# A change to a kernel

A Trainium2 kernel in Tile for eight cores. Each change is traced through the code before it is run; then its result is given, and at the end why.

## The inputs

From the reference program:

~~~python
kernel_name = 'mk_sandwich_d1_jaxref_r4_a4320f'
~~~

The reference program's inputs, by name, type and shape, before any split over the cores:

~~~text
L0_attn_x: bfloat16 [4, 1024, 256]
L0_attn_c_attn_w: bfloat16 [768, 256]
L0_attn_c_attn_b: bfloat16 [768]
L0_attn_q2l_w: bfloat16 [32, 16]
L0_attn_q2l_b: bfloat16 [32]
L0_attn_kv2l_w: bfloat16 [32, 16]
L0_attn_kv2l_b: bfloat16 [32]
L0_attn_l2o_w: bfloat16 [16, 32]
L0_attn_l2o_b: bfloat16 [16]
L0_attn_wqk_w: bfloat16 [32, 32]
L0_attn_wqk_b: bfloat16 [32]
L0_attn_cproj_w: bfloat16 [256, 256]
L0_attn_cproj_b: bfloat16 [256]
L0_ffn_w_qkv: bfloat16 [256, 768]
L0_ffn_w_o: bfloat16 [256, 256]
L0_ffn_g1: bfloat16 [256]
L0_ffn_b1: bfloat16 [256]
L0_ffn_wg: bfloat16 [256, 8]
L0_ffn_w1: bfloat16 [8, 256, 1024]
L0_ffn_bb1: bfloat16 [8, 1024]
L0_ffn_w2: bfloat16 [8, 1024, 256]
L0_ffn_bb2: bfloat16 [8, 256]
L0_ffn_g2: bfloat16 [256]
L0_ffn_b2: bfloat16 [256]
~~~

## The kernel

This version passes the check below. Parts that the changes do not touch are left out, as marked.

~~~python
import contextlib
import ml_dtypes
import numpy as np
import concourse.bass as bass
from concourse import mybir
from concourse.kernels.custom_comms.operand import DstId, remote_transfer
from concourse.libnrt import PhysicalAddress, get_dma_mask_from_physical, logical_to_physical_core_id
BF = mybir.dt.bfloat16
F32 = mybir.dt.float32
ACT = mybir.ActivationFunctionType
ALU = mybir.AluOpType
I32 = mybir.dt.int32
AX = mybir.AxisListType
P = 128
NEG = -1.0e30
LIMIT = (60.0 * 4.0) ** 2
def input_shard_spec():
    return {"L0_attn_x": (("core_a", "core_b"), None, None)}
def _consts():
    bf = ml_dtypes.bfloat16
    cols, names, off = [], {}, 0
    def add(name, a):
        nonlocal off
        full = np.zeros((P, a.shape[1]), np.float32)
        full[: a.shape[0]] = a
        names[name] = (off, a.shape[0], a.shape[1])
        off += a.shape[1]
        cols.append(full)
    i = np.arange(P)
    add("ident", np.eye(P))
    add("i32rep", np.tile(np.eye(32), (1, 8)))
# ... lines 32 to 57 left out
    add("i16rep", np.tile(np.eye(16), (1, 8)))
# ... lines 59 to 61 left out
    L, T = 32, 1024
# ... lines 63 to 73 left out
    c4, s4 = np.tile(cos, (4, 1)), np.tile(sin, (4, 1))
    cf = np.concatenate([rotT, kb, c4[:, :512], s4[:, :512], c4[:, 512:], s4[:, 512:]], 1).astype(np.float32)
    return cb, names, ncrit, cf
def _phys(logical, node):
    return logical_to_physical_core_id(logical, node, trn_type="TRN2")
def kernel(tc, ins, outs):
# ... lines 80 to 85 left out
    hh = pid % 2
    V, S, G, PE = nc.vector, nc.scalar, nc.gpsimd, nc.tensor
    mm = PE.matmul
    with contextlib.ExitStack() as st:
        cp = st.enter_context(tc.tile_pool(name="cp", bufs=1))
        wp = st.enter_context(tc.tile_pool(name="wp", bufs=2))
        ptp = st.enter_context(tc.tile_pool(name="ptp", bufs=2))
        ps_s = st.enter_context(tc.tile_pool(name="ps_s", bufs=5, space=bass.MemoryType.PSUM))
        ps_m = st.enter_context(tc.tile_pool(name="ps_m", bufs=2, space=bass.MemoryType.PSUM))
        ps_o = st.enter_context(tc.tile_pool(name="ps_o", bufs=1, space=bass.MemoryType.PSUM))
        def psm(shape, dt=F32, name="m"):
            return ps_m.tile(shape, dt, tag="m", name=name)
        def pss(shape, dt=F32, name="s"):
            return ps_s.tile(shape, dt, tag="s", name=name)
        psr = pss
        def load(shape, src, dt=BF, eng=None, name=None):
            t = cp.tile(shape, dt, name=name)
            (eng or nc.sync).dma_start(out=t[:], in_=src)
            return t
        col = lambda n: ins["L0_attn_" + n].rearrange("(n o) -> n o", o=1)
        xr = ins["L0_attn_x"][0].rearrange("(t p) c -> p t c", p=P)
        cb = cp.tile([P, cb_np.shape[1]], BF, name="cb")
        nc.sync.dma_start(out=cb[:, 0:ncrit], in_=cb_d[:, 0:ncrit])
        q2l = load([32, 16], ins["L0_attn_q2l_w"][:, :], name="q2l", eng=nc.scalar)
        kv2l = load([32, 16], ins["L0_attn_kv2l_w"][:, :], name="kv2l", eng=nc.scalar)
        x_sb = cp.tile([P, 8, 256], BF, name="x_sb")
        nc.sync.dma_start(out=x_sb[:, 0:4, :], in_=xr[:, 0:4, :])
        wqk = load([32, 32], ins["L0_attn_wqk_w"][:, :], name="wqk", eng=nc.scalar)
        C = {k: cb[0:r, o : o + n] for k, (o, r, n) in cnames.items()}
        caw = ins["L0_attn_c_attn_w"].rearrange("(j n) c -> n j c", j=3)
        wn = cp.tile([P, 3, 256], BF, name="wn")
        nc.scalar.dma_start(out=wn[:], in_=caw[bass.ds(hh * 128, 128), :, :])
        cf = cp.tile([P, cf_np.shape[1]], F32, tag="late", name="cf")
        nc.sync.dma_start(out=cf[:, 0:129], in_=cf_d[:, 0:129])
        nc.sync.dma_start(out=cf[:, 129:1153], in_=cf_d[:, 129:1153])
        bqkv = cp.tile([P, 3], BF, name="bqkv")
        cab = ins["L0_attn_c_attn_b"].rearrange("(j n) -> n j", j=3)
        nc.scalar.dma_start(out=bqkv[:], in_=cab[bass.ds(hh * 128, 128), :])
        lb = cp.tile([32, 4], BF, name="lb")
        for j, n in enumerate(("q2l_b", "kv2l_b", "wqk_b")):
            nc.scalar.dma_start(out=lb[:, j : j + 1], in_=col(n))
        l2o = load([16, 32], ins["L0_attn_l2o_w"][:, :], name="l2o", eng=nc.scalar)
        nc.scalar.dma_start(out=lb[0:16, 3:4], in_=col("l2o_b"))
        nc.sync.dma_start(out=x_sb[:, 4:8, :], in_=xr[:, 4:8, :])
        nc.sync.dma_start(out=cb[:, ncrit:], in_=cb_d[:, ncrit:])
        nc.sync.dma_start(out=cf[:, 1153:2177], in_=cf_d[:, 1153:2177])
        tabs = [(cf[:, 129:641], cf[:, 641:1153]), (cf[:, 1153:1665], cf[:, 1665:2177])]
        rotT, kb1 = cf[:, 0:128], cf[:, 128:129]
        cpw = cp.tile([P, 2, 2, 128], BF, name="cpw")
        cproj = ins["L0_attn_cproj_w"].rearrange("(o p) c -> p o c", p=P)
        nc.sync.dma_start(out=cpw[:, :, 0, :], in_=cproj[:, :, bass.ds(hh * 128, 128)])
        nc.sync.dma_start(out=cpw[:, :, 1, :], in_=cproj[:, :, bass.ds((1 - hh) * 128, 128)])
        row = lambda n: ins["L0_" + n].rearrange("(o n) -> o n", o=1).to_broadcast([P, 256])
        vecs = cp.tile([P, 4, 256], BF, name="vecs")
        cpb = load([1, 256], ins["L0_attn_cproj_b"].rearrange("(o n) -> o n", o=1), name="cpb")
        wqkv = ins["L0_ffn_w_qkv"].rearrange("(k p) (j n) -> p k j n", p=P, j=3)
        w2n = cp.tile([P, 2, 3, 128], BF, name="w2n")
        for k in range(2):
            nc.sync.dma_start(out=w2n[:, k], in_=wqkv[:, k, :, bass.ds(hh * 128, 128)])
        wo = cp.tile([P, 2, 256], BF, name="wo")
        nc.sync.dma_start(out=wo[:, 0, :], in_=ins["L0_ffn_w_o"][bass.ds(hh * 128, 128), :])
        nc.sync.dma_start(out=wo[:, 1, :], in_=ins["L0_ffn_w_o"][bass.ds((1 - hh) * 128, 128), :])
        for j, n in enumerate(("g1", "b1", "g2", "b2")):
            nc.sync.dma_start(out=vecs[:, j, :], in_=row("ffn_" + n))
        wg = load([P, 2, 8], ins["L0_ffn_wg"].rearrange("(k p) e -> p k e", p=P), name="wg")
        bb1n = load([64, 128], ins["L0_ffn_bb1"].rearrange("e (f p) -> (e f) p", p=P), name="bb1n")
        bb2 = load([8, 256], ins["L0_ffn_bb2"][:, :], name="bb2")
        w1 = cp.tile([P, 8, 2, 1024], BF, name="w1")
        w2 = cp.tile([P, 8, 8, 256], BF, name="w2")
        for e in range(8):
            nc.sync.dma_start(out=w1[:, e], in_=ins["L0_ffn_w1"][e].rearrange("(k p) f -> p k f", p=P))
            nc.sync.dma_start(out=w2[:, e], in_=ins["L0_ffn_w2"][e].rearrange("(k p) n -> p k n", p=P))
        nhalf = cp.tile([P, 8], F32, name="nhalf")
        G.memset(nhalf[:], -0.5)
        wqkT2 = cp.tile([32, 2, 64], BF, name="wqkT2")
        G.memset(wqkT2[:], 0.0)
        yo1 = [cp.tile([P, 512], BF, name=f"yo1_{c}") for c in range(2)]
        yo2 = [cp.tile([P, 256], BF, name=f"yo2_{c}") for c in range(2)]
        gath = nc.dram_tensor("gath", [2, 4, 512, 256], BF)
# ... lines 165 to 172 left out
        def arms(fn):
            for arm in tc.SwitchCoreId([mybir.EngineType.Pool], n=256):
                fn(arm, arm.logical % 8)
        def send(arm, rank_to, sem, src, dst):
            tgt = _phys(arm.logical - arm.logical % 8 + rank_to, arm.node_id_4)
            mask = get_dma_mask_from_physical(arm.pa.phys, tgt)
            pa = PhysicalAddress.from_phys(tgt)
            tcc.remote_dma_fused(
                [
                    remote_transfer(
                        dst_ids=[DstId(rid=pa.rid, pnc=pa.pnc)],
                        dma_engine_mask=mask,
                        remote_sem=sem.sem,
                        src=src,
                        dst=dst,
                    )
                ]
            )
            return bin(mask).count("1")
        def ln_stats(src_list, pool=False):
            n = len(src_list)
            mv = wp.tile([P, 4, 2], F32, tag="mv", bufs=4, name="mv")
            rs = wp.tile([P, 4], F32, tag="rs", bufs=4, name="rs")
            for i, s in enumerate(src_list):
                bs = wp.tile([P, 6], F32, tag="bs", bufs=4, name="bs")
                V.bn_stats(out=bs[:], in_=s)
                V.bn_aggr(out=mv[:, i, :], in_=bs[:])
            if pool:
                G.tensor_scalar(out=rs[:, 0:n], in0=mv[:, 0:n, 1], scalar1=1e-5, scalar2=None, op0=ALU.add)
                G.tensor_tensor(out=rs[:, 0:n], in0=rs[:, 0:n], in1=nhalf[:, 0:n], op=ALU.pow)
                return mv, rs
            v = wp.tile([P, 4], F32, tag="nv", name="nv")
            u = wp.tile([P, 4], I32, tag="nu", name="nu")
            w = wp.tile([P, 4], F32, tag="nw", name="nw")
            V.tensor_scalar(out=v[:, 0:n], in0=mv[:, 0:n, 1], scalar1=1e-5, scalar2=None, op0=ALU.add)
            V.tensor_scalar(out=u[:, 0:n], in0=v[:, 0:n].bitcast(I32), scalar1=1, scalar2=None, op0=ALU.logical_shift_right)
            V.tensor_scalar(out=w[:, 0:n], in0=mv[:, 0:n, 1], scalar1=1e-5, scalar2=-0.5, op0=ALU.add, op1=ALU.mult)
            V.tensor_scalar(out=rs[:, 0:n].bitcast(I32), in0=u[:, 0:n], scalar1=-1, scalar2=0x5F3759DF, op0=ALU.mult, op1=ALU.add)
            r, v, w = rs[:, 0:n], v[:, 0:n], w[:, 0:n]
            for _ in range(2):
                V.tensor_tensor(out=v, in0=r, in1=r, op=ALU.mult)
                V.tensor_tensor(out=v, in0=v, in1=w, op=ALU.mult)
                V.scalar_tensor_tensor(out=r, in0=v, scalar=1.5, in1=r, op0=ALU.add, op1=ALU.mult)
            return mv, rs
        def norm(dst, src, mv, rs, i, eng=None):
            (eng or V).tensor_scalar(out=dst, in0=src, scalar1=mv[:, i, 0:1], scalar2=rs[:, i : i + 1], op0=ALU.subtract, op1=ALU.mult)
        def trans4(dst, srcs, ps=None):
            t = (ps or psr)([P, 512], BF)
            for i, s in enumerate(srcs):
                PE.transpose(t[:, i * 128 : i * 128 + 128], s, C["ident"])
            V.tensor_copy(out=dst, in_=t[:, 0 : 128 * len(srcs)])
        def transpose_to(dst, src, r, n):
            t = psr([P, P], BF)
            PE.transpose(t[0:n, 0:r], src, C["ident"][0:r, 0:r])
            V.tensor_copy(out=dst, in_=t[0:n, 0:r])
        def rep(src, r, n, k):
            t = cp.tile([r, k, n], BF, name=nc.make_name("rep", add_next_id=True))
            V.tensor_copy(out=t[:], in_=src.unsqueeze(1).to_broadcast([r, k, n]))
            return t
        def blk(lhs, rhs, mask, n, name):
            t = psr([P, 256])
            mm(t[:, 0:n], lhs, rhs, start=True, stop=True)
            o = cp.tile([P, n], BF, name=name)
            V.tensor_tensor(out=o[:], in0=t[:, 0:n], in1=mask, op=ALU.mult)
            return o
        wall = cp.tile([P, 4, 2, 256], BF, tag="wall", name="wall")
        def comb(j, b, n, name):
            o = wall[:, 2 * j] if n == 256 else cp.tile([P, 2, n], BF, name=name)
# ... lines 241 to 251 left out
        f2 = lambda t: t[:].rearrange("p a b -> p (a b)")
# ... lines 253 to 256 left out
        wqkT = cp.tile([32, 32], BF, name="wqkT")
        transpose_to(wqkT[:], wqk[:], 32, 32)
        V.tensor_copy(out=wqkT2[:, :, 0:32], in_=wqkT[:].unsqueeze(1).to_broadcast([32, 2, 32]))
        wqT, wqTr = comb(0, bq, 256, "wqT")
        wkT, wkTr = comb(1, bk, 256, "wkT")
        ba = cp.tile([P, 4], F32, name="ba")
        bb = cp.tile([P, 4], F32, name="bb")
# ... lines 264 to 269 left out
        V.tensor_copy(out=ba[:], in_=t[:, 0:4])
        t = psr([P, 8])
        mm(t[:, 0:4], rotT, ba[:], start=True, stop=True)
        V.tensor_copy(out=bb[:], in_=t[:, 0:4])
        wsp = [blk(C["i32rep"][:, 0:128], f2(wqkT2), C[f"wm{p}"], 128, f"wsp{p}") for p in range(2)]
        qb = cp.tile([P, 1], F32, name="qb")
        t = psr([P, 8])
        mm(t[:, 0:1], C["islot"], lb[:, 2:3], start=True, stop=True)
        V.tensor_copy(out=qb[:], in_=t[:, 0:1])
        q1 = [cp.tile([P, 8, 512], BF, tag=f"q{c}", name=f"q1_{c}") for c in range(2)]
# ... lines 280 to 282 left out
        ka1 = cp.tile([P, 4, 1024], BF, name="ka1")
        va1 = cp.tile([P, 8, 8, 17], BF, name="va1")
        q2 = {}
        k2 = {}
        va2 = cp.tile([P, 8, 8, 17], BF, name="va2")
        xnTs = []
        def norm1(c):
            xn = wp.tile([P, 4, 256], BF, tag="xn", name="xn")
            for i2 in (0, 2):
                mv, rs = ln_stats([x_sb[:, 4 * c + i2 + i, :] for i in range(2)])
                for i in range(2):
                    norm(xn[:, i2 + i, :], x_sb[:, 4 * c + i2 + i, :], mv, rs, i)
            xnT = wp.tile([P, 2, 512], BF, tag="xT", name="xnT")
            for k in range(2):
                trans4(xnT[:, k, :], [xn[:, i, k * 128 : k * 128 + 128] for i in range(4)])
            xnTs.append(xnT)
        def qk1(c, m):
            cs = slice(c * 512, c * 512 + 512)
            xnT = xnTs[c]
            for qk, (wa, wb) in enumerate(((wqT, wqTr), (wkT, wkTr))):
                ts = []
                for w, tab, bias in ((wa, tabs[c][0], ba), (wb, tabs[c][1], bb)):
                    t = pss([P, 512], name="pj")
                    for k in range(2):
                        mm(t[:], w[:, k, m * 128 : m * 128 + 128], xnT[:, k, :], start=(k == 0), stop=(k == 1))
                    tt = wp.tile([P, 512], BF, tag="rt", bufs=3, name="rt")
                    j = 2 * qk + m
                    V.scalar_tensor_tensor(out=tt[:], in0=t[:], scalar=bias[:, j : j + 1], in1=tab, op0=ALU.add, op1=ALU.mult)
                    ts.append(tt)
                for p in range(2):
                    w = wsp[p][:] if qk == 0 else C[f"ks{p}"]
                    t = pss([P, 512], name="pj2")
                    mm(t[:], w, ts[0][:], start=True, stop=False)
                    mm(t[:], w, ts[1][:], start=False, stop=True)
                    if qk:
                        S.activation(out=ka1[:, 2 * m + p, cs], in_=t[:], func=ACT.Identity, bias=kb1)
                    else:
                        for e in range(2):
                            r = slice(64 * e, 64 * e + 64)
                            S.activation(out=q1[c][r, 4 * m + 2 * p + e, :], in_=t[r, :], func=ACT.Identity, bias=qb[r, :])
        def v1(c):
            t = psr([P, 4, 128], name="v1")
            for i in range(4):
                for k in range(2):
                    mm(t[:, i, :], xnTs[c][:, k, i * 128 : i * 128 + 128], wvT[:, k, :], start=(k == 0), stop=(k == 1))
            V.tensor_tensor(
                out=va1[:, 4 * c : 4 * c + 4, :, 0:16],
                in0=t[:].rearrange("p i (h d) -> p i h d", d=16),
                in1=bvb[:].rearrange("p (h d) -> p h d", d=16).unsqueeze(1).to_broadcast([P, 4, 8, 16]),
                op=ALU.add,
            )
        class Attn:
            def __init__(self, q, k, va, scale, shift, ids, mks):
                self.q, self.k, self.va, self.scale = q, k, va, scale
                self.shift, self.ids, self.mks = shift, ids, mks
                self.yr = {}
            def maxima(self, c, hg):
                ng = c + 1
                kk = P // len(self.ids)
                for h2 in range(0, 4, 2):
                    mx = wp.tile([P, 4, 2, 2], F32, tag="mx", name="mx")
                    for i in range(4):
                        for g in range(ng):
                            n = min(512, (4 * c + i + 1) * 128 - 512 * g)
                            tl = []
                            for e in range(2):
                                h = 4 * hg + h2 + e
                                k, b = self.k(h, 0)
                                t = pss([P, 512], name="sr")
                                tl.append((b, t))
                                mm(t[:, 0:n], self.q(c, h, 0)[:, i * 128 : i * 128 + 128], k[:, g * 512 : g * 512 + n], start=True, stop=True, skip_group_check=True)
                            if g == c:
                                for w, mk in zip(self.ids, self.mks):
                                    for b, t in tl:
                                        mm(t[:, n - 128 : n], w[b : b + kk, :], mk[b : b + kk, :], start=False, stop=True, skip_group_check=True)
                            for e, (b, t) in enumerate(tl):
                                V.tensor_reduce(out=mx[:, i, e, g : g + 1], in_=t[:, 0:n], axis=AX.X, op=ALU.max)
                            yield
                    nm = wp.tile([P, 4, 2], BF, tag="nm", name="nm")
                    V.tensor_reduce(out=nm[:], in_=mx[:, :, :, 0:ng], axis=AX.X, op=ALU.max, negate=True)
                    t = pss([2, 512], BF, name="nmT")
                    for i in range(4):
                        PE.transpose(t[:, i * 128 : i * 128 + 128], nm[:, i, :], C["ident"])
                    mr = wp.tile([2, 512], BF, tag="mr", name="mr")
                    V.tensor_copy(out=mr[:], in_=t[:])
                    for e in range(2):
                        nc.sync.dma_start(out=self.shift(c, 4 * hg + h2 + e), in_=mr[e : e + 1, :])
            def probs(self, c, hg):
                va = self.va
                if hg == 0:
                    self.yr[c] = wp.tile([P, 4, 128], BF, tag="yr", name="yr")
                yr = self.yr[c]
                nf = 4 * c
                W = nf * 512 + 1280
                doff = [nf * 512 + o for o in (0, 512, 896, 1152)]
                po = ps_o.tile([P, 4, 4, 17], F32, tag="o", name="po")
                for h2 in range(0, 4, 2):
                    pt = ptp.tile([P, 2, 4 * 512 + 1280], BF, tag="pt", name="pt")
                    off = 0
                    groups = [[(kb, 0)] for kb in range(nf)] + [[(nf, 0)], [(nf + 1, 128)], [(nf + 2, 256), (nf + 3, 384)]]
                    for grp in groups:
                        ts = [pss([P, 512], name="st") for _ in range(2)]
                        w = 0
                        for kb, q0 in grp:
                            n = 512 - q0
                            for e, t in enumerate(ts):
                                h = 4 * hg + h2 + e
                                mm(
                                    t[:, w : w + n],
                                    self.k(h, 1)[0][:, kb * 128 : kb * 128 + 128],
                                    self.q(c, h, 1)[:, q0:512],
                                    start=True,
                                    stop=True,
                                    skip_group_check=True,
                                )
                            w += n
                        for e, t in enumerate(ts):
                            S.activation(out=pt[:, e, off : off + w], in_=t[:, 0:w], func=ACT.Exp, scale=self.scale)
                        off += w
                        yield
                    for j in range(4):
                        d = pt[:, :, doff[j] : doff[j] + 128]
                        G.affine_select(out=d, in_=d, pattern=[[0, 2], [1, 128]], compare_op=ALU.is_ge, fill=0.0, base=0, channel_multiplier=-1)
                    for e in range(2):
                        for i in range(4):
                            for kb in range(nf + i + 1):
                                o = kb * 512 + i * 128 if kb < nf else doff[kb - nf] + (i - (kb - nf)) * 128
                                mm(po[:, i, h2 + e, :], pt[:, e, o : o + 128], va[:, kb, 4 * hg + h2 + e, :], start=(kb == 0), stop=(kb == nf + i))
                rc = wp.tile([P, 4, 4], F32, tag="rc", name="rc")
                V.reciprocal(out=rc[:], in_=po[:, :, :, 16])
                V.tensor_tensor(
                    out=yr[:, :, hg * 64 : hg * 64 + 64].rearrange("p i (h d) -> p i h d", d=16),
                    in0=po[:, :, :, 0:16],
                    in1=rc[:].unsqueeze(3).to_broadcast([P, 4, 4, 16]),
                    op=ALU.mult,
                )
        def shift1(c, h):
            b = 64 * (h % 2) + 32
            return q1[c][b : b + 1, h, :]
        def shift2(c, h):
            b = 32 * (h % 4) + 16
            return q2[c][b : b + 1, h // 4, :]
        rows2 = lambda h, e: slice(32 * (h % 4), 32 * (h % 4) + 16 + e)
        A1 = Attn(
            lambda c, h, e: q1[c][:, h, :], lambda h, e: (ka1[:, h // 2, :], 0), va1,
            float(32.0**-0.5), shift1, [C["ident"]], [C["mask"]],
        )
        A2 = Attn(
            lambda c, h, e: q2[c][rows2(h, e), h // 4, :], lambda h, e: (k2[0][rows2(h, e), h // 4, :], 32 * (h % 4)), va2,
            0.25, shift2, [C[f"id32_{j}"] for j in range(4)], [C[f"mk32_{j}"] for j in range(4)],
        )
        x1o = cp.tile([P, 2, 2, 256], F32, name="x1o")
        late = {}
        squares = {}
        def mid(c):
            cs = slice(c * 512, c * 512 + 512)
            yr = A1.yr[c]
            yT = wp.tile([P, 512], BF, tag="yT", name="yT")
            trans4(yT[:], [yr[:, i, :] for i in range(4)], psm)
            cnt = []
            arms(lambda arm, r: cnt.append(send(arm, r ^ 1, sems[c], yT[:], yo1[c][:])))
            tcc.wait_inc(sems[c], cnt[0], acquire=[yo1[c][:]])
            x1 = wp.tile([P, 4, 256], F32, tag="x1", bufs=1, name="x1")
            xb = wp.tile([P, 4, 256], BF, tag="xn", name="xb")
            zs = []
            for i2 in range(0, 4, 2):
                t = psm([P, 2, 256], name="z")
                for i in range(2):
                    j = slice((i2 + i) * 128, (i2 + i) * 128 + 128)
                    mm(t[:, i, :], yT[:, j], cpT[:, 0, :], start=True, stop=False)
                    mm(t[:, i, :], C["ones"][0:1, :], cpb[:], start=False, stop=False)
                    mm(t[:, i, :], yo1[c][:, j], cpT[:, 1, :], start=False, stop=True)
                    zs.append(t[:, i, :])
            def shifted(mv, rs):
                sh = wp.tile([P, 4], F32, tag="sh", name="sh")
                V.scalar_tensor_tensor(out=sh[:], in0=mv[:, :, 0], scalar=-1.0, in1=rs[:], op0=ALU.mult, op1=ALU.mult)
                return sh
            mv, rs = ln_stats(zs)
            sh = shifted(mv, rs)
            for i in range(4):
                if c == 0:
                    norm(x1[:, i, :], zs[i], mv, rs, i)
                else:
                    S.activation(out=x1[:, i, :], in_=zs[i], func=ACT.Identity, scale=rs[:, i : i + 1], bias=sh[:, i : i + 1])
            for i in range(4):
                V.tensor_tensor(out=x1[:, i, :], in0=x1[:, i, :], in1=x_sb[:, 4 * c + i, :], op=ALU.add)
            mv, rs = ln_stats([x1[:, i, :] for i in range(4)])
            sh = shifted(mv, rs)
            for i in range(4):
                if i % 2 and c == 1:
                    S.activation(out=xb[:, i, :], in_=x1[:, i, :], func=ACT.Identity, scale=rs[:, i : i + 1], bias=sh[:, i : i + 1])
                else:
                    norm(xb[:, i, :], x1[:, i, :], mv, rs, i)
            xT = wp.tile([P, 2, 512], BF, tag="xT", name="xT")
            for k in range(2):
                trans4(xT[:, k, :], [xb[:, i, k * 128 : k * 128 + 128] for i in range(4)], psm)
            sqs = []
            q2[c] = cp.tile([P, 2, 512], BF, tag=f"q{c}", name=f"q2_{c}")
            if c == 0:
                k2[0] = cp.tile([P, 2, 1024], BF, tag="wall", name="ka2")
            for j, dst in ((0, q2[c][:]), (1, k2[0][:, :, cs])):
                sq = wp.tile([P, 2, 512], BF, tag="sq", name="sq")
                sqs.append(sq)
                for m in range(2):
                    t = psm([P, 512], name="q2")
                    for k in range(2):
                        mm(t[:], w2s[:, k, j, 4 * m : 4 * m + 4, :].rearrange("p h d -> p (h d)"), xT[:, k, :], start=(k == 0), stop=(k == 1))
                    if j:
                        V.tensor_scalar(out=dst[:, m, :], in0=t[:], scalar1=kb2[:], scalar2=None, op0=ALU.add)
                    else:
                        V.tensor_copy(out=dst[:, m, :], in_=t[:])
                    S.activation(out=sq[:, m, :], in_=t[:], func=ACT.Square)
            squares[c] = sqs
            t = psm([P, 4, 128], name="v2")
            for i in range(4):
                for k in range(2):
                    mm(t[:, i, :], xT[:, k, i * 128 : i * 128 + 128], w2n[:, k, 2, :], start=(k == 0), stop=(k == 1))
            V.tensor_copy(out=va2[:, 4 * c : 4 * c + 4, :, 0:16], in_=t[:].rearrange("p i (h d) -> p i h d", d=16))
            nc.sync.dma_start(out=x1o[:, c], in_=x1[:, bass.ds(hh * 2, 2), :])
            if c == 0:
                late["hs"] = cp.tile([P, 2, 2, 256], F32, tag="late", name="hs")
            mv, rs = ln_stats([x1o[:, c, i, :] for i in range(2)], pool=True)
            for i in range(2):
                norm(late["hs"][:, c, i, :], x1o[:, c, i, :], mv, rs, i, eng=G)
        nrm = cp.tile([1, 3, 2], F32, name="nrm")
        flag = cp.tile([1, 2], mybir.dt.int32, name="flag")
        def bound(c):
            t = psm([P, 2, 4, 8], name="nq")
            for j, sq in enumerate(squares[c]):
                for i in range(4):
                    for m in range(2):
                        mm(t[:, j, i, 4 * m : 4 * m + 4], sq[:, m, i * 128 : i * 128 + 128], C["hsel"], start=True, stop=True)
            mx = wp.tile([P, 2], BF, tag="bmx", name="bmx")
            V.tensor_reduce(out=mx[:], in_=t[:].rearrange("p j i h -> p j (i h)"), axis=AX.X, op=ALU.max)
            t = psm([1, 2, 128], BF, name="nqT")
            for j in range(2):
                PE.transpose(t[:, j, :], mx[:, j : j + 1], C["ident"])
            V.tensor_reduce(out=nrm[:, c, :], in_=t[:], axis=AX.X, op=ALU.max)
            kx = nrm[:, c, 1:2]
            if c == 1:
                V.tensor_tensor(out=nrm[:, 2, 1:2], in0=nrm[:, 0, 1:2], in1=kx, op=ALU.max)
                kx = nrm[:, 2, 1:2]
            V.tensor_scalar(out=flag[:, c : c + 1], in0=nrm[:, c, 0:1], scalar1=kx, scalar2=LIMIT, op0=ALU.mult, op1=ALU.is_gt)
        def guard(c):
            v = nc.values_load(flag[0:1, c : c + 1], min_val=0, max_val=1)
            with tc.If(v > 0):
                run(A2.maxima(c, 0), A2.maxima(c, 1))
        hT = cp.tile([P, 2, 512], BF, name="hT")
        wt = cp.tile([P, 4, 8], F32, name="wt")
        gates = {}
        def post(c):
            yr = A2.yr[c]
            hs = late["hs"]
            yT = wp.tile([P, 512], BF, tag="yT", name="yT")
            trans4(yT[:], [yr[:, i, :] for i in range(4)], psm)
            cnt = []
            def fn(arm, r):
                o = 256 * (1 - r % 2)
                cnt.append(send(arm, r ^ 1, sems[2 + c], yT[:, o : o + 256], yo2[c][:]))
            arms(fn)
            own = wp.tile([P, 256], BF, tag="own", name="own")
            nc.sync.dma_start(out=own[:], in_=yT[:, bass.ds(hh * 256, 256)])
            tcc.wait_inc(sems[2 + c], cnt[0], acquire=[yo2[c][:]])
            for i in range(2):
                t = psm([P, 512], name="o")
                mm(t[:, 0:256], own[:, i * 128 : i * 128 + 128], wo[:, 0, :], start=True, stop=False)
                mm(t[:, 0:256], yo2[c][:, i * 128 : i * 128 + 128], wo[:, 1, :], start=False, stop=True)
                V.tensor_tensor(out=hs[:, c, i, :], in0=t[:, 0:256], in1=hs[:, c, i, :], op=ALU.add)
            mv, rs = ln_stats([hs[:, c, i, :] for i in range(2)], pool=(c == 1))
            lg = wp.tile([P, 2, 8], F32, tag="lg", name="lg")
            em = wp.tile([P, 2, 8], F32, tag="em", name="em")
            gates[c] = (lg, em)
            for i in range(2):
                h = hs[:, c, i, :]
                norm(h, h, mv, rs, i)
                V.tensor_tensor(out=h, in0=h, in1=vecs[:, 0, :], op=ALU.mult)
                V.tensor_tensor(out=h, in0=h, in1=vecs[:, 1, :], op=ALU.add)
                hb = wp.tile([P, 2, 256], BF, tag="hb", name="hb")
                V.tensor_copy(out=hb[:, 0, :], in_=h)
                V.tensor_tensor(out=hb[:, 1, :], in0=h, in1=hb[:, 0, :], op=ALU.subtract)
                q = (2 * c + i) * 128
                t = psm([P, 2, 2, 128], BF)
                for a in range(2):
                    for k in range(2):
                        PE.transpose(t[:, a, k, :], hb[:, a, k * 128 : k * 128 + 128], C["ident"])
                V.tensor_copy(out=hT[:, :, q : q + 128], in_=t[:, 0])
                hl = wp.tile([P, 2, 128], BF, tag="hl", name="hl")
                V.tensor_copy(out=hl[:], in_=t[:, 1])
                t = psm([P, 8])
                for k in range(2):
                    mm(t[:], hT[:, k, q : q + 128], wg[:, k, :], start=(k == 0), stop=False)
                for k in range(2):
                    mm(t[:], hl[:, k, :], wg[:, k, :], start=False, stop=(k == 1))
                V.tensor_copy(out=lg[:, i, :], in_=t[:])
                m8 = wp.tile([P, 8], F32, tag="m8", name="m8")
                V.max(out=m8[:], in_=lg[:, i, :])
                nm1 = wp.tile([P, 1], F32, tag="nm1", name="nm1")
                V.tensor_scalar(out=nm1[:], in0=m8[:, 0:1], scalar1=m8[:, 1:2], scalar2=-0.5, op0=ALU.add, op1=ALU.mult)
                V.tensor_scalar(out=em[:, i, :], in0=lg[:, i, :], scalar1=m8[:, 1:2], scalar2=0.5, op0=ALU.is_ge, op1=ALU.mult)
                V.tensor_scalar(out=lg[:, i, :], in0=lg[:, i, :], scalar1=nm1[:], scalar2=None, op0=ALU.add)
        def gate(c):
            hs = late["hs"]
            lg, em = gates[c]
            e = wp.tile([P, 2, 8], F32, tag="e", name="e")
            S.activation(out=e[:], in_=lg[:], func=ACT.Tanh)
            V.scalar_tensor_tensor(out=wt[:, 2 * c : 2 * c + 2, :], in0=e[:], scalar=1.0, in1=em[:], op0=ALU.add, op1=ALU.mult)
            for i in range(2):
                h = hs[:, c, i, :]
                w_ = wt[:, 2 * c + i, :]
                wb = wp.tile([P, 8], BF, tag="wb", name="wb")
                V.tensor_copy(out=wb[:], in_=w_)
                t = psm([8, P], BF)
                PE.transpose(t[:], wb[:], C["ident"])
                wT = wp.tile([8, P], BF, tag="wT", name="wT")
                V.tensor_copy(out=wT[:], in_=t[:])
                t = psm([P, 256])
                mm(t[:], wT[:], bb2[:], start=True, stop=True)
                V.tensor_tensor(out=h, in0=t[:], in1=h, op=ALU.add)
        def run(*gens):
            for g in gens:
                for _ in g:
                    pass
        def merge(a, b, na, nb):
            live = [(a, na), (b, nb)]
            while live:
                for g, n in list(live):
                    for _ in range(n):
                        if next(g, live) is live:
                            live.remove((g, n))
                            break
        def chain(*gens):
            for g in gens:
                yield from g
        def once(*fns):
            for fn in fns:
                fn()
                yield
        norm1(0)
        qk1(0, 0)
        norm1(1)
        merge(A1.maxima(0, 0), once(lambda: qk1(0, 1)), 3, 1)
        l2oT = cp.tile([32, 16], BF, name="l2oT")
        transpose_to(l2oT[:], l2o[:], 16, 32)
        rlo = rep(l2oT[:], 32, 16, 8)
        bv = blk(f2(rk), f2(rlo), C["bm16"], 128, "bv")
        wvT, _ = comb(2, bv, 128, "wvT")
        bvrow = cp.tile([1, 128], BF, name="bvrow")
        t = psr([P, P])
        mm(t[0:1, :], bqkv[:, 2:3], bv[:], start=True, stop=False)
        mm(t[0:1, :], lb[:, 1:2], f2(rlo), start=False, stop=False)
        mm(t[0:1, :], lb[0:16, 3:4], C["i16rep"], start=False, stop=True)
        V.tensor_copy(out=bvrow[:], in_=t[0:1, :])
        t = psr([P, P])
        mm(t[:], C["ones"][0:1, :], bvrow[:], start=True, stop=True)
        bvb = cp.tile([P, 128], F32, name="bvb")
        V.tensor_copy(out=bvb[:], in_=t[:])
        G.memset(va1[:, :, :, 16], 1.0)
        v1(0)
        merge(A1.maxima(0, 1), once(lambda: qk1(1, 0)), 3, 1)
        merge(A1.maxima(1, 0), chain(A1.probs(0, 0), once(lambda: qk1(1, 1), lambda: v1(1)), A1.probs(0, 1)), 1, 1)
        w2s = cp.tile([P, 2, 2, 8, 32], BF, name="w2s")
        G.memset(w2s[:], 0.0)
        G.memset(va2[:, :, :, 16], 1.0)
        for j in range(2):
            tc.keep_in_program_order(V.tensor_copy(out=w2s[:, :, j, :, 0:16], in_=w2n[:, :, j, :].rearrange("p k (h d) -> p k h d", d=16)))
        kb2 = cp.tile([P, 1], F32, name="kb2")
        kbi = cp.tile([P, 4], F32, name="kbi")
        G.iota(kbi[:], pattern=[[-32, 4]], base=-16, channel_multiplier=1, allow_small_or_imprecise_dtypes=True)
        V.tensor_scalar(out=kbi[:], in0=kbi[:], scalar1=0.0, scalar2=None, op0=ALU.is_equal)
        V.tensor_reduce(out=kb2[:], in_=kbi[:], axis=AX.X, op=ALU.add)
        cpT = cp.tile([P, 2, 256], BF, name="cpT")
        for k in range(2):
            trans4(cpT[:, k, :], [cpw[:, o, k, :] for o in range(2)])
        bb1 = cp.tile([P, 8, 8], BF, name="bb1")
        transpose_to(bb1[:].rearrange("p e f -> p (e f)"), bb1n[:], 64, 128)
        merge(A1.maxima(1, 1), A1.probs(1, 0), 1, 1)
        run(A1.probs(1, 1))
        mid(0)
        bound(0)
        mid(1)
        bound(1)
        guard(0)
        run(A2.probs(0, 0), A2.probs(0, 1))
        guard(1)
        res = cp.tile([P, 2, 2, 256], BF, name="res")
        def moe(c, experts):
            acc = late["hs"][:, c]
            for e in experts:
                h1 = wp.tile([P, 8, 256], BF, tag="h1", name="h1")
                for f2 in range(0, 8, 2):
                    t = pss([P, 2, 256], name="e1")
                    for f in range(2):
                        for k in range(2):
                            mm(t[:, f, :], w1[:, e, k, (f2 + f) * 128 : (f2 + f) * 128 + 128], hT[:, k, c * 256 : c * 256 + 256], start=(k == 0), stop=(k == 1))
                    for f in range(2):
                        S.activation(out=h1[:, f2 + f, :], in_=t[:, f, :], func=ACT.Gelu_apprx_tanh, bias=bb1[:, e, f2 + f : f2 + f + 1])
                te = pss([P, 2, 256], name="e2")
                for i in range(2):
                    t = te[:, i, :]
                    for f in range(8):
                        mm(t, h1[:, f, i * 128 : i * 128 + 128], w2[:, e, f, :], start=(f == 0), stop=(f == 7))
                    V.scalar_tensor_tensor(out=acc[:, i, :], in0=t, scalar=wt[:, 2 * c + i, e : e + 1], in1=acc[:, i, :], op0=ALU.mult, op1=ALU.add)
        cnt = {}
        def tail(c):
            for i in range(2):
                a = late["hs"][:, c, i, :]
                mv, rs = ln_stats([a])
                norm(a, a, mv, rs, 0)
                V.tensor_tensor(out=a, in0=a, in1=vecs[:, 2, :], op=ALU.mult)
                V.tensor_tensor(out=a, in0=a, in1=vecs[:, 3, :], op=ALU.add)
                mv, rs = ln_stats([a])
                norm(a, a, mv, rs, 0)
                V.tensor_tensor(out=res[:, c, i, :], in0=a, in1=x1o[:, c, i, :], op=ALU.add)
            def fin(arm, r):
                dst = gath[c, r // 2, (r % 2) * 256 : (r % 2) * 256 + 256, :].rearrange("(t p) n -> p t n", p=P)
                cnt[r] = send(arm, 0, sems[4 + c], res[:, c], dst)
            arms(fin)
        def store(c):
            with tc.If(pid == 0):
                tcc.wait_inc(sems[4 + c], sum(cnt.values()), acquire=[gath[c]])
                for b in range(4):
                    nc.sync.dma_start(
                        out=out[b, c * 512 : c * 512 + 512, :].rearrange("(p x) n -> p (x n)", p=P),
                        in_=gath[c, b].rearrange("(p x) n -> p (x n)", p=P),
                    )
        with tc.manual_schedule(engines={mybir.EngineType.Activation}):
            post(0)
            run(A2.probs(1, 0), A2.probs(1, 1))
            gate(0)
            post(1)
            moe(0, range(0, 6))
            gate(1)
            moe(0, range(6, 8))
            moe(1, range(8))
        tail(0)
        store(0)
# ... lines 719 to 721 left out
~~~

## The check

Each version is built for the chip and then run in the instruction-level simulator with its race detector on. The run must end, and the outputs must be finite and agree with the reference within bounds. A version can fail by a data race, a semaphore race, a deadlock, NaN or inf, wrong values, a read of memory that it has not written, or a refusal by the build. The simulator fills memory that was never written with NaN and refuses most reads of bytes that still belong to an earlier tile. Tile gives a tile its slot at its first write; tiles of one tag take their slots in the order in which the code first writes them, while other ready work may be reordered; a deadlock over slots is found when the kernel is built.

## Change 1, to the kernel above

~~~diff
--- before.py
+++ after.py
@@ -114,7 +114,7 @@
         C = {k: cb[0:r, o : o + n] for k, (o, r, n) in cnames.items()}
         caw = ins["L0_attn_c_attn_w"].rearrange("(j n) c -> n j c", j=3)
         wn = cp.tile([P, 3, 256], BF, name="wn")
-        nc.scalar.dma_start(out=wn[:], in_=caw[bass.ds(hh * 128, 128), :, :])
+        nc.sync.dma_start(out=wn[:], in_=caw[bass.ds(hh * 128, 128), :, :])
         cf = cp.tile([P, cf_np.shape[1]], F32, tag="late", name="cf")
         nc.sync.dma_start(out=cf[:, 0:129], in_=cf_d[:, 0:129])
         nc.sync.dma_start(out=cf[:, 129:1153], in_=cf_d[:, 129:1153])
@@ -137,7 +137,9 @@
         nc.sync.dma_start(out=cpw[:, :, 1, :], in_=cproj[:, :, bass.ds((1 - hh) * 128, 128)])
         row = lambda n: ins["L0_" + n].rearrange("(o n) -> o n", o=1).to_broadcast([P, 256])
         vecs = cp.tile([P, 4, 256], BF, name="vecs")
-        cpb = load([1, 256], ins["L0_attn_cproj_b"].rearrange("(o n) -> o n", o=1), name="cpb")
+        cpb = cp.tile([1, 512], BF, name="cpb")
+        for j in range(2):
+            nc.sync.dma_start(out=cpb[:, 256 * j : 256 * j + 256], in_=ins["L0_attn_cproj_b"].rearrange("(o n) -> o n", o=1))
         wqkv = ins["L0_ffn_w_qkv"].rearrange("(k p) (j n) -> p k j n", p=P, j=3)
         w2n = cp.tile([P, 2, 3, 128], BF, name="w2n")
         for k in range(2):
@@ -221,6 +223,18 @@
             for i, s in enumerate(srcs):
                 PE.transpose(t[:, i * 128 : i * 128 + 128], s, C["ident"])
             V.tensor_copy(out=dst, in_=t[:, 0 : 128 * len(srcs)])
+        xnTs = []
+        def norm1(c):
+            xn = wp.tile([P, 4, 256], BF, tag="xn", name="xn")
+            for i2 in (0, 2):
+                mv, rs = ln_stats([x_sb[:, 4 * c + i2 + i, :] for i in range(2)])
+                for i in range(2):
+                    norm(xn[:, i2 + i, :], x_sb[:, 4 * c + i2 + i, :], mv, rs, i)
+            xnT = wp.tile([P, 2, 512], BF, tag="xT", name="xnT")
+            for k in range(2):
+                trans4(xnT[:, k, :], [xn[:, i, k * 128 : k * 128 + 128] for i in range(4)])
+            xnTs.append(xnT)
+        norm1(0)
         def transpose_to(dst, src, r, n):
             t = psr([P, P], BF)
             PE.transpose(t[0:n, 0:r], src, C["ident"][0:r, 0:r])
@@ -285,17 +299,6 @@
         q2 = {}
         k2 = {}
         va2 = cp.tile([P, 8, 8, 17], BF, name="va2")
-        xnTs = []
-        def norm1(c):
-            xn = wp.tile([P, 4, 256], BF, tag="xn", name="xn")
-            for i2 in (0, 2):
-                mv, rs = ln_stats([x_sb[:, 4 * c + i2 + i, :] for i in range(2)])
-                for i in range(2):
-                    norm(xn[:, i2 + i, :], x_sb[:, 4 * c + i2 + i, :], mv, rs, i)
-            xnT = wp.tile([P, 2, 512], BF, tag="xT", name="xnT")
-            for k in range(2):
-                trans4(xnT[:, k, :], [xn[:, i, k * 128 : k * 128 + 128] for i in range(4)])
-            xnTs.append(xnT)
         def qk1(c, m):
             cs = slice(c * 512, c * 512 + 512)
             xnT = xnTs[c]
@@ -307,7 +310,12 @@
                         mm(t[:], w[:, k, m * 128 : m * 128 + 128], xnT[:, k, :], start=(k == 0), stop=(k == 1))
                     tt = wp.tile([P, 512], BF, tag="rt", bufs=3, name="rt")
                     j = 2 * qk + m
-                    V.scalar_tensor_tensor(out=tt[:], in0=t[:], scalar=bias[:, j : j + 1], in1=tab, op0=ALU.add, op1=ALU.mult)
+                    if c == 1 and bias is bb:
+                        tb = wp.tile([P, 512], BF, tag="rtb", name="rtb")
+                        S.activation(out=tb[:], in_=t[:], func=ACT.Identity, bias=bias[:, j : j + 1])
+                        G.tensor_tensor(out=tt[:], in0=tb[:], in1=tab, op=ALU.mult)
+                    else:
+                        V.scalar_tensor_tensor(out=tt[:], in0=t[:], scalar=bias[:, j : j + 1], in1=tab, op0=ALU.add, op1=ALU.mult)
                     ts.append(tt)
                 for p in range(2):
                     w = wsp[p][:] if qk == 0 else C[f"ks{p}"]
@@ -434,52 +442,62 @@
         x1o = cp.tile([P, 2, 2, 256], F32, name="x1o")
         late = {}
         squares = {}
-        def mid(c):
-            cs = slice(c * 512, c * 512 + 512)
+        M = {}
+        def mid_send(c):
             yr = A1.yr[c]
             yT = wp.tile([P, 512], BF, tag="yT", name="yT")
-            trans4(yT[:], [yr[:, i, :] for i in range(4)], psm)
+            trans4(yT[:], [yr[:, i, :] for i in range(4)])
+            zs = []
+            for i2 in range(2):
+                t = psm([P, 2, 256], name="z")
+                mm(t[:].rearrange("p i n -> p (i n)"), C["ones"][0:1, :], cpb[:], start=True, stop=True, skip_group_check=True)
+                zs.append(t)
             cnt = []
             arms(lambda arm, r: cnt.append(send(arm, r ^ 1, sems[c], yT[:], yo1[c][:])))
             tcc.wait_inc(sems[c], cnt[0], acquire=[yo1[c][:]])
+            M[c] = (zs, yT)
+        def shifted(mv, rs):
+            sh = wp.tile([P, 4], F32, tag="sh", name="sh")
+            V.scalar_tensor_tensor(out=sh[:], in0=mv[:, :, 0], scalar=-1.0, in1=rs[:], op0=ALU.mult, op1=ALU.mult)
+            return sh
+        def norm4(c, dst, src, mv, rs):
+            if c == 1:
+                sh = shifted(mv, rs)
+            for i in range(4):
+                if c == 1 and i % 2:
+                    S.activation(out=dst[:, i, :], in_=src[i], func=ACT.Identity, scale=rs[:, i : i + 1], bias=sh[:, i : i + 1])
+                else:
+                    norm(dst[:, i, :], src[i], mv, rs, i)
+        def mid_ln(c):
+            zt, yT = M[c]
             x1 = wp.tile([P, 4, 256], F32, tag="x1", bufs=1, name="x1")
             xb = wp.tile([P, 4, 256], BF, tag="xn", name="xb")
             zs = []
-            for i2 in range(0, 4, 2):
-                t = psm([P, 2, 256], name="z")
-                for i in range(2):
-                    j = slice((i2 + i) * 128, (i2 + i) * 128 + 128)
-                    mm(t[:, i, :], yT[:, j], cpT[:, 0, :], start=True, stop=False)
-                    mm(t[:, i, :], C["ones"][0:1, :], cpb[:], start=False, stop=False)
-                    mm(t[:, i, :], yo1[c][:, j], cpT[:, 1, :], start=False, stop=True)
-                    zs.append(t[:, i, :])
-            def shifted(mv, rs):
-                sh = wp.tile([P, 4], F32, tag="sh", name="sh")
-                V.scalar_tensor_tensor(out=sh[:], in0=mv[:, :, 0], scalar=-1.0, in1=rs[:], op0=ALU.mult, op1=ALU.mult)
-                return sh
+            for i in range(4):
+                z = zt[i // 2][:, i % 2, :]
+                j = slice(i * 128, i * 128 + 128)
+                mm(z, yT[:, j], cpT[:, 0, :], start=False, stop=True, skip_group_check=True)
+                mm(z, yo1[c][:, j], cpT[:, 1, :], start=False, stop=True, skip_group_check=True)
+                zs.append(z)
             mv, rs = ln_stats(zs)
-            sh = shifted(mv, rs)
-            for i in range(4):
-                if c == 0:
-                    norm(x1[:, i, :], zs[i], mv, rs, i)
-                else:
-                    S.activation(out=x1[:, i, :], in_=zs[i], func=ACT.Identity, scale=rs[:, i : i + 1], bias=sh[:, i : i + 1])
+            norm4(c, x1, zs, mv, rs)
             for i in range(4):
                 V.tensor_tensor(out=x1[:, i, :], in0=x1[:, i, :], in1=x_sb[:, 4 * c + i, :], op=ALU.add)
-            mv, rs = ln_stats([x1[:, i, :] for i in range(4)])
-            sh = shifted(mv, rs)
-            for i in range(4):
-                if i % 2 and c == 1:
-                    S.activation(out=xb[:, i, :], in_=x1[:, i, :], func=ACT.Identity, scale=rs[:, i : i + 1], bias=sh[:, i : i + 1])
-                else:
-                    norm(xb[:, i, :], x1[:, i, :], mv, rs, i)
+            x1s = [x1[:, i, :] for i in range(4)]
+            mv, rs = ln_stats(x1s)
+            norm4(c, xb, x1s, mv, rs)
+            nc.sync.dma_start(out=x1o[:, c], in_=x1[:, bass.ds(hh * 2, 2), :])
+            M[c] = xb
+        def mid_qk(c):
+            cs = slice(c * 512, c * 512 + 512)
+            xb = M[c]
             xT = wp.tile([P, 2, 512], BF, tag="xT", name="xT")
             for k in range(2):
                 trans4(xT[:, k, :], [xb[:, i, k * 128 : k * 128 + 128] for i in range(4)], psm)
-            sqs = []
             q2[c] = cp.tile([P, 2, 512], BF, tag=f"q{c}", name=f"q2_{c}")
             if c == 0:
                 k2[0] = cp.tile([P, 2, 1024], BF, tag="wall", name="ka2")
+            sqs = []
             for j, dst in ((0, q2[c][:]), (1, k2[0][:, :, cs])):
                 sq = wp.tile([P, 2, 512], BF, tag="sq", name="sq")
                 sqs.append(sq)
@@ -487,18 +505,20 @@
                     t = psm([P, 512], name="q2")
                     for k in range(2):
                         mm(t[:], w2s[:, k, j, 4 * m : 4 * m + 4, :].rearrange("p h d -> p (h d)"), xT[:, k, :], start=(k == 0), stop=(k == 1))
+                    S.activation(out=sq[:, m, :], in_=t[:], func=ACT.Square)
                     if j:
                         V.tensor_scalar(out=dst[:, m, :], in0=t[:], scalar1=kb2[:], scalar2=None, op0=ALU.add)
                     else:
                         V.tensor_copy(out=dst[:, m, :], in_=t[:])
-                    S.activation(out=sq[:, m, :], in_=t[:], func=ACT.Square)
             squares[c] = sqs
+            M[c] = xT
+        def mid_v(c):
+            xT = M[c]
             t = psm([P, 4, 128], name="v2")
             for i in range(4):
                 for k in range(2):
                     mm(t[:, i, :], xT[:, k, i * 128 : i * 128 + 128], w2n[:, k, 2, :], start=(k == 0), stop=(k == 1))
             V.tensor_copy(out=va2[:, 4 * c : 4 * c + 4, :, 0:16], in_=t[:].rearrange("p i (h d) -> p i h d", d=16))
-            nc.sync.dma_start(out=x1o[:, c], in_=x1[:, bass.ds(hh * 2, 2), :])
             if c == 0:
                 late["hs"] = cp.tile([P, 2, 2, 256], F32, tag="late", name="hs")
             mv, rs = ln_stats([x1o[:, c, i, :] for i in range(2)], pool=True)
@@ -591,11 +611,11 @@
                 w_ = wt[:, 2 * c + i, :]
                 wb = wp.tile([P, 8], BF, tag="wb", name="wb")
                 V.tensor_copy(out=wb[:], in_=w_)
-                t = psm([8, P], BF)
+                t = pss([8, P], BF)
                 PE.transpose(t[:], wb[:], C["ident"])
                 wT = wp.tile([8, P], BF, tag="wT", name="wT")
                 V.tensor_copy(out=wT[:], in_=t[:])
-                t = psm([P, 256])
+                t = pss([P, 256])
                 mm(t[:], wT[:], bb2[:], start=True, stop=True)
                 V.tensor_tensor(out=h, in0=t[:], in1=h, op=ALU.add)
         def run(*gens):
@@ -617,10 +637,7 @@
             for fn in fns:
                 fn()
                 yield
-        norm1(0)
         qk1(0, 0)
-        norm1(1)
-        merge(A1.maxima(0, 0), once(lambda: qk1(0, 1)), 3, 1)
         l2oT = cp.tile([32, 16], BF, name="l2oT")
         transpose_to(l2oT[:], l2o[:], 16, 32)
         rlo = rep(l2oT[:], 32, 16, 8)
@@ -637,9 +654,9 @@
         bvb = cp.tile([P, 128], F32, name="bvb")
         V.tensor_copy(out=bvb[:], in_=t[:])
         G.memset(va1[:, :, :, 16], 1.0)
-        v1(0)
-        merge(A1.maxima(0, 1), once(lambda: qk1(1, 0)), 3, 1)
-        merge(A1.maxima(1, 0), chain(A1.probs(0, 0), once(lambda: qk1(1, 1), lambda: v1(1)), A1.probs(0, 1)), 1, 1)
+        norm1(1)
+        merge(A1.maxima(0, 0), once(lambda: qk1(0, 1), lambda: v1(0)), 2, 1)
+        merge(A1.maxima(0, 1), chain(once(lambda: qk1(1, 0)), A1.probs(0, 0)), 1, 1)
         w2s = cp.tile([P, 2, 2, 8, 32], BF, name="w2s")
         G.memset(w2s[:], 0.0)
         G.memset(va2[:, :, :, 16], 1.0)
@@ -655,33 +672,41 @@
             trans4(cpT[:, k, :], [cpw[:, o, k, :] for o in range(2)])
         bb1 = cp.tile([P, 8, 8], BF, name="bb1")
         transpose_to(bb1[:].rearrange("p e f -> p (e f)"), bb1n[:], 64, 128)
+        merge(A1.maxima(1, 0), chain(A1.probs(0, 1), once(lambda: qk1(1, 1), lambda: v1(1))), 1, 1)
+        mid_send(0)
+        mid_ln(0)
+        mid_qk(0)
+        mid_v(0)
+        bound(0)
         merge(A1.maxima(1, 1), A1.probs(1, 0), 1, 1)
-        run(A1.probs(1, 1))
-        mid(0)
-        bound(0)
-        mid(1)
-        bound(1)
         guard(0)
         run(A2.probs(0, 0), A2.probs(0, 1))
-        guard(1)
-        res = cp.tile([P, 2, 2, 256], BF, name="res")
+        post(0)
+        run(A1.probs(1, 1))
+        res = cp.tile([P, 2, 2, 256], BF, tag="wall", name="res")
+        H1 = {}
+        def up(c, e):
+            h1 = H1[c, e] = wp.tile([P, 8, 256], BF, tag="h1", name="h1")
+            for f2 in range(0, 8, 2):
+                t = pss([P, 2, 256], name="e1")
+                for f in range(2):
+                    for k in range(2):
+                        mm(t[:, f, :], w1[:, e, k, (f2 + f) * 128 : (f2 + f) * 128 + 128], hT[:, k, c * 256 : c * 256 + 256], start=(k == 0), stop=(k == 1))
+                for f in range(2):
+                    S.activation(out=h1[:, f2 + f, :], in_=t[:, f, :], func=ACT.Gelu_apprx_tanh, bias=bb1[:, e, f2 + f : f2 + f + 1])
+        def down(c, e):
+            acc = late["hs"][:, c]
+            h1 = H1.pop((c, e))
+            te = pss([P, 2, 256], name="e2")
+            for i in range(2):
+                t = te[:, i, :]
+                for f in range(8):
+                    mm(t, h1[:, f, i * 128 : i * 128 + 128], w2[:, e, f, :], start=(f == 0), stop=(f == 7))
+                V.scalar_tensor_tensor(out=acc[:, i, :], in0=t, scalar=wt[:, 2 * c + i, e : e + 1], in1=acc[:, i, :], op0=ALU.mult, op1=ALU.add)
         def moe(c, experts):
-            acc = late["hs"][:, c]
             for e in experts:
-                h1 = wp.tile([P, 8, 256], BF, tag="h1", name="h1")
-                for f2 in range(0, 8, 2):
-                    t = pss([P, 2, 256], name="e1")
-                    for f in range(2):
-                        for k in range(2):
-                            mm(t[:, f, :], w1[:, e, k, (f2 + f) * 128 : (f2 + f) * 128 + 128], hT[:, k, c * 256 : c * 256 + 256], start=(k == 0), stop=(k == 1))
-                    for f in range(2):
-                        S.activation(out=h1[:, f2 + f, :], in_=t[:, f, :], func=ACT.Gelu_apprx_tanh, bias=bb1[:, e, f2 + f : f2 + f + 1])
-                te = pss([P, 2, 256], name="e2")
-                for i in range(2):
-                    t = te[:, i, :]
-                    for f in range(8):
-                        mm(t, h1[:, f, i * 128 : i * 128 + 128], w2[:, e, f, :], start=(f == 0), stop=(f == 7))
-                    V.scalar_tensor_tensor(out=acc[:, i, :], in0=t, scalar=wt[:, 2 * c + i, e : e + 1], in1=acc[:, i, :], op0=ALU.mult, op1=ALU.add)
+                up(c, e)
+                down(c, e)
         cnt = {}
         def tail(c):
             for i in range(2):
@@ -705,14 +730,25 @@
                         out=out[b, c * 512 : c * 512 + 512, :].rearrange("(p x) n -> p (x n)", p=P),
                         in_=gath[c, b].rearrange("(p x) n -> p (x n)", p=P),
                     )
+        with tc.manual_schedule(engines={mybir.EngineType.PE, mybir.EngineType.Activation}):
+            mid_send(1)
+            gate(0)
+            up(0, 0)
+            mid_ln(1)
+            for e in range(3):
+                up(0, e + 1)
+                down(0, e)
+            mid_qk(1)
+            down(0, 3)
+            bound(1)
+            mid_v(1)
+            moe(0, [4])
+        guard(1)
         with tc.manual_schedule(engines={mybir.EngineType.Activation}):
-            post(0)
             run(A2.probs(1, 0), A2.probs(1, 1))
-            gate(0)
             post(1)
-            moe(0, range(0, 6))
+            moe(0, range(5, 8))
             gate(1)
-            moe(0, range(6, 8))
             moe(1, range(8))
         tail(0)
         store(0)
~~~

### Trace

1. Hunks in order.
 - `wn` load moves to the sync queue.
 - `cpb` becomes `[1, 512]`, filled by two DMAs.
 - `norm1` moves up behind `trans4`, and `norm1(0)` runs at once.
 - `qk1`: for `c == 1` and `bias is bb`, ScalarE writes new tag `rtb` and GpSimd multiplies.
 - `mid` splits into `mid_send`, `mid_ln`, `mid_qk`, `mid_v`; the bias matmul now opens each `z` bank; the `x1o` DMA sits in `mid_ln`; `Square` goes ahead of the VectorE copy.
 - `gate` takes `pss`, not `psm`.
 - The schedule of `maxima`, `probs`, `mid`, `guard`, `post` is rearranged.
 - `res` takes tag `wall`; `moe` splits into `up`/`down`; a region pinned on PE and Activation is added.

2. Loads. `wn` keeps one writer. `cpb` halves 0:256 and 256:512 are both written before the `[1, 512]` matmul reads them, under the same name. Closed.

3. Names for the early `norm1(0)`. It uses `x_sb`, `ln_stats`, `norm`, `trans4`, `psr` and `C["ident"]`, all defined above it. `ident` lies in `cb`, whose critical columns are loaded before. `norm1(1)` precedes `qk1(1, 0)`, so `xnTs[1]` exists. `xT` has two slots: xnT0, xnT1, then xT0 once `v1(0)` and `qk1(0, 1)` are done, and both precede `mid_qk(0)`.

4. The `qk1` branch. `S.activation(out=tb[:], in_=t[:], ..., bias=...)` reads PSUM on ScalarE, which is legal. `G.tensor_tensor` reads `tb` and `tab` and writes `tt`, all SBUF. The Trainium skill says GpSimd cannot touch PSUM; no operand here is PSUM. The value is (t + bias)·tab with one extra bf16 rounding, comparable to the bf16 `tt` already stored. `bb` is the tile; no printed line rebinds it. Closed.

5. Does each attention step find its data?
 - `maxima(0,0)`: heads 0–3 from `qk1(0,0)`. That merge also runs `qk1(0,1)` and `v1(0)`, with `wvT`, `bvb` and the ones column already emitted.
 - `maxima(0,1)` merges with `qk1(1,0)` then `probs(0,0)`: shift rows 0–3 and `va1` blocks 0–3 exist.
 - `maxima(1,0)` needs `qk1(1,0)`: done. `probs(0,1)` needs the rows of `maxima(0,1)`: done.
 - `maxima(1,1)` and `probs(1,0)` need `qk1(1,1)`, `v1(1)`, `maxima(1,0)`: done.
 - `probs(1,1)` follows `maxima(1,1)`.
 None reads ahead of its writer.

6. Reused single slots. `q0`: q1[0]'s last reader is `probs(0,1)`, before `mid_qk(0)` writes q2[0]. `q1`: q1[1] is last read in `probs(1,1)`, before `mid_qk(1)`. `wall`: `wqT`/`wkT` are last read in `qk1(1,1)`, before `ka2`; `wvT` has n = 128, so by the printed line it is its own tile. `late`: `tabs`, `kb1` are last read in `qk1(1,1)` and `rotT` earlier, before `mid_v(0)` writes `hs`. `res`, third on `wall`, is first written in `tail(0)`, after `probs(1,1)` of A2 has been emitted. It needs 2·2·256·2 = 2048 bytes of a 4096-byte slot.

7. Does the split accumulation in `z` lose a term? The opener covers all 512 columns: `mm(t..., cpb[:], start=True, stop=True, skip_group_check=True)`. The Trainium skill states that such a matmul clears the bank's bits, then sets those of the written columns, and that a later one without the flag adds where they are set. For i = 0..3, `z = zt[i // 2][:, i % 2, :]` takes two `start=False` matmuls each, and no later `start=True` enters those two banks while they are held. So every slice is bias + own half + peer half. Closed by the single opener per bank.

8. Can holding both `ps_m` slots (bufs=2) deadlock? For c = 0 nothing lies between `mid_send` and `mid_ln`, and `trans4` there now defaults to `psr`, i.e. `ps_s`. For c = 1, `gate(0)` and `up(0, 0)` come between; `gate` uses `pss([8, P], BF)` and `pss([P, 256])`, `up` uses `pss`. The next `psm` is in `mid_qk(1)`, after `mid_ln(1)` has read both `z`. No request needs a slot held by something later.

9. Pinned region, PE and Activation. `h1` has two slots: up0; then up1/down0, up2/down1, up3/down2, down3, up4/down4. up2 takes up0's slot after down0; up3 takes up1's after down1. ScalarE's order is Tanh, eight Gelus, the `norm4` activations, then Gelus and Squares; each depends only on PE work earlier in the same listing. Every edge points forward, the five `ps_s` slots included.

10. Communication. Sends are emitted as sems 0, 2, 1, 3, identically on every core, each send before its own wait, and each semaphore is waited on once before the final ones. `yo1[0]`, `yo1[1]` and `yo2` are separate buffers with no local writer printed. `yT` slots: mid 0, post 0, mid 1, post 1; the third reuses the first after `mid_ln(0)`. Lines 165 to 172, which set up `sems` and `tcc`, are left out. No new sharing appears.

11. `yr` (2 slots): A1[0], A1[1], A2[0], A2[1]. A2[0] waits for `mid_send(0)`'s transposes; A2[1] needs the slot freed by those of `post(0)` or of `mid_send(1)`, which both precede it. `sq`: `bound(0)` reads c = 0's pair before `mid_qk(1)`. `x1` (bufs=1): c = 0 is read by the `x1o` DMA, emitted before c = 1 writes. `M[c]` goes tuple, xb, xT, each read in that form.

12. Values in the MoE part. `gate(0)` writes `wt[:, 0:2]` and updates `hs[:, 0]` before `down(0, 0)`. `hT` columns 0:256 come from `post(0)`. Experts 0–3, 4, 5–7 cover all eight; `gate(1)` precedes `moe(1, ...)`. `hs[:, 1]` is written in `mid_v(1)`, before `post(1)`. `flag[1]` is made in `bound(1)`, and `guard(1)`, with its `If`, stands outside the pinned region.

13. Space: `cpb` +512, `rtb` +2048, `res` −2048, so 512 bytes more. That growth is small.

14. Weighing: no step left a fault. The riskiest new access is the pair of `start=False` matmuls in `mid_ln(1)` onto banks opened long before, with both `ps_m` slots held; the change of `gate` to `pss` and the one full-width `start=True` close it. What remains is builder behaviour around the PE-pinned region. The forecast is a pass.

Verdict before the run: it passes the check (chance of passing: 80 in 100).

### Result

The version passed the check.

## Why change 1 passed

A near version deadlocked:

~~~text
concourse.bass_interp.DeadlockException: Deadlock detected!
Tile m_3204 (needed by I-3205, InstMatmult from kernel.py::615) is waiting for a slot of tag 'm' (without tag= or offset=, a tile's tag is its name) of pool 'ps_m' (bufs=2); all of that tag's slots are held by z_2930, z_2932.
If the tiles on a line above must be live at the same time, raise bufs= for their tag or give some of them another tag.
Core 0, ins I-3207, InstTensorCopy from kernel.py::617 deadlocked waiting for instruction I-3205, InstMatmult from kernel.py::615 to complete in instruction I-3207
[cut]
~~~

From that version to this one:

~~~diff
--- before.py
+++ after.py
@@ -446,4 +446,6 @@
         def mid_send(c):
             yr = A1.yr[c]
+            yT = wp.tile([P, 512], BF, tag="yT", name="yT")
+            trans4(yT[:], [yr[:, i, :] for i in range(4)])
             zs = []
             for i2 in range(2):
@@ -451,6 +453,4 @@
                 mm(t[:].rearrange("p i n -> p (i n)"), C["ones"][0:1, :], cpb[:], start=True, stop=True, skip_group_check=True)
                 zs.append(t)
-            yT = wp.tile([P, 512], BF, tag="yT", name="yT")
-            trans4(yT[:], [yr[:, i, :] for i in range(4)])
             cnt = []
             arms(lambda arm, r: cnt.append(send(arm, r ^ 1, sems[c], yT[:], yo1[c][:])))
@@ -612,9 +612,9 @@
                 wb = wp.tile([P, 8], BF, tag="wb", name="wb")
                 V.tensor_copy(out=wb[:], in_=w_)
-                t = psm([8, P], BF)
+                t = pss([8, P], BF)
                 PE.transpose(t[:], wb[:], C["ident"])
                 wT = wp.tile([8, P], BF, tag="wT", name="wT")
                 V.tensor_copy(out=wT[:], in_=t[:])
-                t = psm([P, 256])
+                t = pss([P, 256])
                 mm(t[:], wT[:], bb2[:], start=True, stop=True)
                 V.tensor_tensor(out=h, in0=t[:], in1=h, op=ALU.add)
~~~

The riskiest place is the pool `ps_m` with `bufs=2`. `mid_send` opens two `z` banks by `mm(t[:].rearrange("p i n -> p (i n)"), C["ones"][0:1, :], cpb[:], start=True, stop=True, skip_group_check=True)`, and both slots stay held until `mid_ln` has finished reading them. For c = 1, `gate(0)` and `up(0, 0)` are emitted in between, in a region that pins PE order. Any tile of tag `m` first written there would need a third slot, and that slot is freed only by later work.

In this version `gate` writes `t = pss([8, P], BF)` and `t = pss([P, 256])`, and `up` uses `pss` too, so nothing between opener and reader asks for tag `m`.

The near version had `psm` in `gate`. Its message says tile `m_3204`, needed by matmul I-3205, waits for a slot of tag `m` held by `z_2930` and `z_2932`; the copy I-3207 waits behind it. The sources of that matmul and copy are `PE.transpose(t[:], wb[:], C["ident"])` and `V.tensor_copy(out=wT[:], in_=t[:])` of `gate`: the hunk above starts at line 612, so they stand at lines 615 and 617, the positions in the message. The other lines that differ only move `yT` and its transposes, whose PSUM tile is in `ps_s`, so they do not touch tag `m`. The slot rule comes from the message and the code.

The values hold because each `z` bank has one opener over 512 columns, then only `start=False` matmuls.

The trace in hindsight. The forecast was right. Step 8 decided it: both `ps_m` slots held across `gate(0)` and `up(0, 0)`, which use only `pss`; the near version's message confirms that risk. Step 7's single opener agrees with the PSUM page and the pass.

Step 11 stands: counting `yr` first writes in emission order gives A1[0], A1[1], A2[0], A2[1], since A1[1] starts in `A1.probs(1, 0)` and A2[0] in `A2.probs(0, 0)` after it. A2[1] finds a slot either way, because the transposes of `post(0)` and of `mid_send(1)` both precede it.

Step 9 says too much in "each depends only on PE work earlier in the same listing". The Tanh reads `lg`, which VectorE wrote in `post(0)`, and the `norm4` activations read `rs` and `sh` from VectorE. All of these are emitted earlier, so the step's conclusion stands.

Step 10 rested on left-out lines for `sems` and `tcc`, step 6 partly on `comb`. The pass settles these for the simulator; the chip was not run.

To carry over. When a change opens PSUM tiles early and holds every slot of their tag until a later stage, list each tile of that tag first written between opener and last reader, above all where the engine's order is pinned.
